# A change to a kernel

A Trainium2 kernel in Tile. Each change is traced through the code before it is run; then its result is given, and at the end why.

## The inputs

From the reference program:

~~~python
kernel_name = 'mk_xattn_seq_d4_seqx_r4_3a6ed1'
~~~

The reference program's inputs, by name, type and shape:

~~~text
x: float32 [4, 1024, 288]
ctx_1152: float32 [4, 64, 288]
mask_BxSxS2_ff0: float32 [4, 1024, 64]
L0_xattn_ln1_g: float32 [288]
L0_xattn_ln1_b: float32 [288]
L0_xattn_wq1: float32 [288, 288]
L0_xattn_bq1: float32 [288]
L0_xattn_wk1: float32 [288, 288]
L0_xattn_bk1: float32 [288]
L0_xattn_wv1: float32 [288, 288]
L0_xattn_bv1: float32 [288]
L0_xattn_wo1: float32 [288, 288]
L0_xattn_bo1: float32 [288]
L0_xattn_ln2_g: float32 [288]
L0_xattn_ln2_b: float32 [288]
L0_xattn_wq2: float32 [288, 288]
L0_xattn_bq2: float32 [288]
L0_xattn_wk2: float32 [288, 288]
L0_xattn_bk2: float32 [288]
L0_xattn_wv2: float32 [288, 288]
L0_xattn_bv2: float32 [288]
L0_xattn_wo2: float32 [288, 288]
L0_xattn_bo2: float32 [288]
L0_xattn_ln3_g: float32 [288]
L0_xattn_ln3_b: float32 [288]
L0_xattn_wfc1: float32 [1152, 288]
L0_xattn_bfc1: float32 [1152]
L0_xattn_wfc2: float32 [288, 1152]
L0_xattn_bfc2: float32 [288]
L1_xattn_Wq: float32 [288, 288]
L1_xattn_Wk: float32 [288, 288]
L1_xattn_Wv: float32 [288, 288]
L1_xattn_Wo: float32 [288, 288]
L1_xattn_Wk_vip: float32 [288, 288]
L1_xattn_Wv_vip: float32 [288, 288]
L1_xattn_Wo_vip: float32 [288, 288]
L2_xattn_ln1_g: float32 [288]
L2_xattn_ln1_b: float32 [288]
L2_xattn_Wq1: float32 [288, 288]
L2_xattn_Wk1: float32 [288, 288]
L2_xattn_Wv1: float32 [288, 288]
L2_xattn_Wo1: float32 [288, 288]
L2_xattn_bo1: float32 [288]
L2_xattn_ln2_g: float32 [288]
L2_xattn_ln2_b: float32 [288]
L2_xattn_Wq2: float32 [288, 288]
L2_xattn_Wk2: float32 [288, 288]
L2_xattn_Wv2: float32 [288, 288]
L2_xattn_Wo2: float32 [288, 288]
L2_xattn_bo2: float32 [288]
L2_xattn_ln3_g: float32 [288]
L2_xattn_ln3_b: float32 [288]
L2_xattn_Wff1: float32 [288, 2304]
L2_xattn_bff1: float32 [2304]
L2_xattn_Wff2: float32 [1152, 288]
L2_xattn_bff2: float32 [288]
L3_xattn_ln1_g: float32 [288]
L3_xattn_ln1_b: float32 [288]
L3_xattn_wq1: float32 [288, 288]
L3_xattn_bq1: float32 [288]
L3_xattn_wk1: float32 [288, 288]
L3_xattn_bk1: float32 [288]
L3_xattn_wv1: float32 [288, 288]
L3_xattn_bv1: float32 [288]
L3_xattn_wo1: float32 [288, 288]
L3_xattn_bo1: float32 [288]
L3_xattn_ln2_g: float32 [288]
L3_xattn_ln2_b: float32 [288]
L3_xattn_wq2: float32 [288, 288]
L3_xattn_bq2: float32 [288]
L3_xattn_wk2: float32 [288, 288]
L3_xattn_bk2: float32 [288]
L3_xattn_wv2: float32 [288, 288]
L3_xattn_bv2: float32 [288]
L3_xattn_wo2: float32 [288, 288]
L3_xattn_bo2: float32 [288]
L3_xattn_ln3_g: float32 [288]
L3_xattn_ln3_b: float32 [288]
L3_xattn_wfc1: float32 [1152, 288]
L3_xattn_bfc1: float32 [1152]
L3_xattn_wfc2: float32 [288, 1152]
L3_xattn_bfc2: float32 [288]
~~~

## The kernel

This version passes the check below. Parts that the changes do not touch are left out, as marked.

~~~python
import math
from contextlib import ExitStack, contextmanager
import concourse.bass as bass
import concourse.tile as tile
from concourse import mybir, bass_isa
from concourse.masks import make_identity
# ... lines 7 to 12 stand in the diff
PSUM = bass.MemoryType.PSUM
P = 128
B, S, C, H, D, T, FF = 4, 1024, 288, 16, 18, 64, 1152
NTB = S // P
NT = B * NTB
CK, NC3 = 96, 3
HP = 32
NG = 4
N_VIP = T - 4
MAGIC = 12582912.0
SCALE = 1.0 / math.sqrt(D)
class Net:
    def __init__(self, ctx, tc):
        self.tc, self.nc = tc, tc.nc
        nc = self.nc
        self.cp = ctx.enter_context(tc.tile_pool(name="const", bufs=1))
        self.wk = None
        self.sm = ctx.enter_context(tc.tile_pool(name="small", bufs=4))
        self.idf = self.cp.tile([P, P], F32, name="idf")
        make_identity(nc, self.idf)
        self.idb = self.cp.tile([P, P], BF16, name="idb")
        nc.vector.tensor_copy(self.idb, self.idf)
        self.ones = self.cp.tile([P, P], F32, name="ones")
# ... lines 36 to 38 left out
    def psum(self, name):
        with (
            self.tc.tile_pool(name=f"{name}a", bufs=3, space=PSUM) as self.pa,
            self.tc.tile_pool(name=f"{name}b", bufs=2, space=PSUM) as self.pb,
        ):
            yield
    @contextmanager
    def work(self, name, bufs=2):
        outer = self.wk
        with self.tc.tile_pool(name=name, bufs=bufs) as self.wk:
            yield
        self.wk = outer
    def ps2(self):
        return self.pa.tile([P, 2, 512], F32, tag="A", name="ps2")
    def ps1(self, dt=F32):
        return self.pb.tile([P, 512 if dt == F32 else 1024], dt, tag="B", name="ps1")
    def tmp(self, n, tag, dt=F32):
        return self.wk.tile([P, n], dt, tag=tag, name=tag)
    def stat(self, shape, tag):
        return self.sm.tile(shape, F32, tag=tag, name=tag)
    def load_bc(self, pool, vec, n, name):
        t = pool.tile([P, n], F32, name=name)
        self.nc.gpsimd.dma_start(t, vec.partition_broadcast(P))
        return t
    def load_w(self, pool, w, n, name, p=CK):
        t = pool.tile([p, w.shape[0] // p, n], F32, name=name)
        self.nc.sync.dma_start(t, w.rearrange("(c p) o -> p c o", p=p))
        return t
    def ln_stats(self, b, eps):
        nc = self.nc
        st = self.stat([P, NTB, 6], "st")
        mv = self.stat([P, NTB, 2], "mv")
        for j in range(NTB):
            nc.vector.bn_stats(st[:, j, :], self.x[:, b * NTB + j, :])
            nc.vector.bn_aggr(mv[:, j, :], st[:, j, :])
        ve = self.stat([P, NTB], "ve")
        nc.vector.tensor_scalar(ve, mv[:, :, 1], eps, None, ALU.add)
        y = self.stat([P, NTB], "lny")
        nc.scalar.activation(y, ve, AF.Ln)
        nc.scalar.activation(y, y, AF.Exp, scale=-0.5)
        t = self.stat([P, NTB], "lnt")
        nc.vector.tensor_tensor(t, y, y, ALU.mult)
        nc.vector.tensor_tensor(t, t, ve, ALU.mult)
        nc.vector.tensor_scalar(t, t, -0.5, 1.5, ALU.mult, ALU.add)
        rstd = self.stat([P, NTB], "rstd")
        nc.vector.tensor_tensor(rstd, y, t, ALU.mult)
        return mv, rstd
    def ln_apply(self, b, j, stats, g, beta):
        nc = self.nc
        mv, rstd = stats
        h = self.tmp(C, "h")
        nc.vector.tensor_scalar(
            h, self.x[:, b * NTB + j, :], mv[:, j, 0:1], rstd[:, j : j + 1], ALU.subtract, ALU.mult
        )
        nc.gpsimd.tensor_tensor(h, h, g, ALU.mult)
        nc.gpsimd.tensor_tensor(h, h, beta, ALU.add)
        return h
    def transpose_f32(self, dst, src, width, n):
        nc = self.nc
        for c0 in range(0, n, 4):
# ... lines 99 to 109 left out
    def quant(self, h, n, width):
        nc = self.nc
        kc = n // width
        am = self.stat([P, 1], "am")
        nc.vector.tensor_reduce(am, h, AX.X, ALU.max, apply_absolute_value=True)
        sc = self.stat([P, 1], "sc")
        nc.vector.tensor_scalar(sc, am, 1.0 / 127.0, 1e-8, ALU.mult, ALU.add)
        rs = self.stat([P, 1], "rs")
        nc.vector.reciprocal(rs, sc)
        t = self.tmp(n, f"qa{n}")
        nc.vector.tensor_scalar(t, h, rs, MAGIC, ALU.mult, ALU.add)
        q = self.tmp(n, f"qb{n}", BF16)
        nc.vector.tensor_scalar(q, t, MAGIC, None, ALU.subtract)
        qT = self.wk.tile([width, kc, P], BF16, tag=f"qT{n}", name="qT")
        for c0 in range(0, kc, 5):
            m = min(5, kc - c0)
            ps = self.ps1(BF16)
            for c in range(m):
                nc.tensor.transpose(
                    ps[:width, c * P : (c + 1) * P],
                    q[:, (c0 + c) * width : (c0 + c + 1) * width],
                    self.idb,
                )
            nc.scalar.copy(
                qT[:, c0 : c0 + m, :], ps[:width, : m * P].rearrange("p (c t) -> p c t", t=P)
            )
        return qT, sc
    def qweight(self, pool, n_out, n_in, width, name):
        w = {
            "n": n_out,
            "T": pool.tile([width, n_in // width, n_out + 1], BF16, name=f"{name}T"),
            "zw": pool.tile([P, n_out], F32, name=f"{name}zw"),
            "nsw": pool.tile([P, n_out], F32, name=f"{name}nsw"),
            "b": pool.tile([P, n_out], F32, name=f"{name}b"),
        }
        self.nc.gpsimd.memset(w["T"][:, :, n_out : n_out + 1], 1.0)
        return w
    def quant_weight(self, pool, w, wd, bias, col0=0):
        nc = self.nc
        n_out, n_in = wd.shape
        oc = n_out // CK
        width, kc, _ = w["T"].shape
        nc.gpsimd.dma_start(w["b"][:, col0 : col0 + n_out], bias.partition_broadcast(P))
        wn = pool.tile([CK, oc, n_in], F32, tag=f"wn{oc}", name="wn")
        nc.sync.dma_start(wn, wd.rearrange("(c p) i -> p c i", p=CK))
        mx = self.sm.tile([CK, oc], F32, tag="wmx", name="wmx")
        mn = self.sm.tile([CK, oc], F32, tag="wmn", name="wmn")
        nc.vector.tensor_reduce(mx, wn, AX.X, ALU.max)
        nc.vector.tensor_reduce(mn, wn, AX.X, ALU.min)
        sw = self.sm.tile([CK, oc], F32, tag="wsw", name="wsw")
        nc.vector.tensor_tensor(sw, mx, mn, ALU.subtract)
        nc.vector.tensor_scalar(sw, sw, 1.0 / 255.0, 1e-8, ALU.mult, ALU.add)
        rsw = self.sm.tile([CK, oc], F32, tag="wrsw", name="wrsw")
# ... lines 163 to 168 left out
            t = self.wk.tile([CK, n_in], F32, tag=f"wt{n_in}", name="wt")
            nc.vector.tensor_scalar(t, wn[:, c, :], rsw[:, c : c + 1], MAGIC, ALU.mult, ALU.add)
            nc.vector.tensor_scalar(t, t, MAGIC, zw[:, c : c + 1], ALU.subtract, ALU.add)
            q = self.wk.tile([CK, n_in], BF16, tag=f"wq{n_in}", name="wq")
# ... lines 173 to 192 left out
                    col = self.wk.tile([CK, P], F32, tag="col", name="col")
# ... lines 194 to 205 left out
    def mm(self, out, lhs, rhs, c0, c1):
        kc = lhs.shape[1]
        for k in range(kc):
            self.nc.tensor.matmul(
                out, lhsT=lhs[:, k, :], rhs=rhs[:, k, c0:c1], start=(k == 0), stop=(k == kc - 1)
            )
    def dequant(self, acc, qsum, sc, w, c0, c1, tag):
        nc = self.nc
        n = c1 - c0
        t = self.tmp(n, tag)
        zw, nsw, tv = w["zw"][:, c0:c1], w["nsw"][:, c0:c1], t
        if len(acc.shape) == 3:
            m = acc.shape[2]
            zw, nsw, tv = (v.rearrange("p (a n) -> p a n", n=m) for v in (zw, nsw, tv))
        nc.vector.scalar_tensor_tensor(tv, zw, qsum, acc, ALU.mult, ALU.subtract)
        nc.vector.scalar_tensor_tensor(tv, tv, sc, nsw, ALU.mult, ALU.mult)
        return t
    def qlinear_residual(self, qT, sc, w, t):
        nc = self.nc
        ps = self.ps1()
        self.mm(ps[:, : C + 1], qT, w["T"], 0, C + 1)
        y = self.dequant(ps[:, :C], ps[:, C : C + 1], sc, w, 0, C, "y")
        nc.gpsimd.tensor_tensor(y, y, w["b"], ALU.add)
        nc.gpsimd.tensor_tensor(self.x[:, t, :], self.x[:, t, :], y, ALU.add)
# ... lines 230 to 232 left out
        ps = self.ps2()
# ... lines 234 to 244 left out
        for pr in range(2):
# ... lines 246 to 274 left out
        ps = self.ps1()
# ... lines 276 to 280 left out
    def pad_tile(self, pool, name, one=False):
# ... lines 282 to 288 left out
    def load_ctx(self, pool, ctxT):
        t = pool.tile([CK, NC3, B, 2, T], F32, name="ctx")
        for r in range(2):
            for c in range(NC3):
                self.nc.sync.dma_start(
                    t[:, c, :, r, :],
                    ctxT[c * CK : (c + 1) * CK, :].rearrange("p (b k) -> p b k", b=B),
                )
        return t
    def ctx_keys_T(self, kbd, pairs, bias=None):
# ... lines 299 to 327 left out
        ps = self.ps2()
# ... lines 329 to 362 left out
    def heads(self, ap):
        return ap.rearrange("p (h d) -> p h d", d=D)
    def per_head(self, ap, n):
        return ap.unsqueeze(2).to_broadcast([P, H, n])
    def quant_block(self, L, w, ctxT, mask, out=None):
# ... lines 368 to 370 left out
    def quant_self(self, L, w):
        tc, nc = self.tc, self.nc
        with tc.tile_pool(name=f"{L}aw", bufs=1) as wp, tc.tile_pool(name=f"{L}at", bufs=1) as at:
# ... lines 374 to 381 left out
            with tc.tile_pool(name=f"{L}ep", bufs=3) as ep, self.work(f"{L}ak"):
# ... lines 383 to 390 left out
    def quant_ctx(self, L, w, ctxT, mask):
        tc, nc = self.tc, self.nc
        with ExitStack() as es:
            wp = es.enter_context(tc.tile_pool(name=f"{L}cw", bufs=1))
            ct = es.enter_context(tc.tile_pool(name=f"{L}ct", bufs=1))
# ... lines 396 to 399 left out
            msk = ct.tile([P, NT, T], F32, name="msk")
# ... lines 401 to 404 left out
            kbd = ct.tile([P, B, NG, 4 * T], F32, name="kbd")
            vbd = ct.tile([P, B, 8, 2 * D], F32, name="vbd")
# ... lines 407 to 412 left out
                bk2 = np_.tile([P, NG], F32, name="bk2")
# ... lines 414 to 466 left out
    def quant_ff(self, L, w, out):
        tc, nc = self.tc, self.nc
        x = self.x
        with ExitStack() as es:
            wp = es.enter_context(tc.tile_pool(name=f"{L}fw", bufs=1))
# ... lines 472 to 509 left out
        stats = self.ln_stats(b, 1e-6)
# ... lines 511 to 543 left out
        for qt in range(NTB):
# ... lines 545 to 569 left out
    def vip_block(self, w, ctxT):
        tc, nc = self.tc, self.nc
        x = self.x
        with (
            tc.tile_pool(name="vw", bufs=1) as wp,
            tc.tile_pool(name="vt", bufs=2) as vt,
# ... lines 576 to 583 left out
            kbd = wp.tile([P, B, NG, 4 * T], F32, name="kbd")
# ... lines 585 to 617 left out
                    qT = vt.tile([P, NG, 512], F32, tag="qT", name="qT")
# ... lines 619 to 680 left out
        nc.vector.tensor_tensor(q["zp"], r[:, 1, :], q["rd"], ALU.mult)
        nc.vector.tensor_scalar(q["zp"], q["zp"], MAGIC, MAGIC, ALU.add, ALU.subtract)
# ... lines 683 to 688 left out
        nc.vector.tensor_reduce(nmn, src, AX.X, ALU.min, negate=True)
# ... lines 690 to 709 left out
        nc.scalar.activation(z, z, AF.Exp, scale=-1.0)
# ... lines 711 to 717 left out
        ps = self.ps1()
# ... lines 719 to 726 left out
    def fq_self_attn(self, w):
        tc, nc = self.tc, self.nc
        with ExitStack() as es:
# ... lines 730 to 735 left out
            mx = gp.tile([P, NT, 3], F32, name="mx")
            nmn = gp.tile([P, NT, 3], F32, name="nmn")
            with tc.tile_pool(name="f1w", bufs=1) as wp, tc.tile_pool(name="f1n", bufs=2) as np_:
# ... lines 739 to 759 left out
            sums = gp.tile([P, NT, H], F32, name="sums")
# ... lines 761 to 767 left out
                qT = at.tile([P, NG, S], F32, tag="qT", name="qT")
# ... lines 769 to 816 left out
            r = gp.tile([P, NT * H], F32, name="rs")
# ... lines 818 to 847 left out
    def fq_ctx_attn(self, w, ctxT):
        tc, nc = self.tc, self.nc
        with ExitStack() as es:
# ... lines 851 to 856 left out
            mx = gp.tile([P, NT, 1], F32, name="mx")
            nmn = gp.tile([P, NT, 1], F32, name="nmn")
            kbd = gp.tile([P, B, NG, 4 * T], F32, name="kbd")
            vbd = gp.tile([P, B, 8, 2 * D], BF16, name="vbd")
# ... lines 861 to 893 left out
                    nc.vector.tensor_scalar(yv, yv, MAGIC, kq["zp"][:, 1:2], ALU.subtract, ALU.add)
                    nc.vector.tensor_scalar(yv, yv, 0.0, 255.0, ALU.max, ALU.min)
                    self.values_bd(vbd, yv, b)
            with tc.tile_pool(name="f2w", bufs=1) as wp:
# ... lines 898 to 915 left out
            sums = gp.tile([P, NT, H], F32, name="sums")
# ... lines 917 to 935 left out
            r = gp.tile([P, NT * H], F32, name="rs")
# ... lines 937 to 953 left out
                nc.vector.tensor_scalar(ssum, ssum, kq["zp"][:, 1:2], None, ALU.mult)
# ... lines 955 to 963 left out
    def fq_ff(self, w):
# ... lines 965 to 967 left out
        with (
            tc.tile_pool(name="f3w", bufs=1) as wp,
            tc.tile_pool(name="f3t", bufs=2) as ft,
            self.work("f3k"),
        ):
            g3 = self.load_bc(wp, w["ln3_g"], C, "g3")
            b3 = self.load_bc(wp, w["ln3_b"], C, "b3")
            w1 = self.load_w(wp, w["Wff1"], 2 * FF, "w1")
            w2 = self.load_w(wp, w["Wff2"], C, "w2", p=P)
# ... lines 977 to 979 left out
            for b in range(B):
                stats = self.ln_stats(b, 1e-5)
                for hf in range(2):
                    hT = ft.tile([CK, NC3, 512], F32, tag="hT", name="hT")
# ... lines 984 to 1005 left out
                    for j in range(4):
                        t = b * NTB + hf * 4 + j
                        ps = self.ps1()
                        self.mm(ps[:, :C], u[:, :, j * P : (j + 1) * P], w2, 0, C)
                        nc.vector.tensor_tensor(x[:, t, :], x[:, t, :], ps[:, :C], ALU.add)
                        nc.gpsimd.tensor_tensor(x[:, t, :], x[:, t, :], bf2, ALU.add)
class General(Net):
    def __init__(self, net):
        self.tc, self.nc, self.wk = net.tc, net.nc, None
        for k in ("cp", "sm", "idf", "idb", "ones", "x"):
            setattr(self, k, getattr(net, k))
class Fast(Net):
# ... lines 1018 to 1024 stand in the diff
    def psum_attn(self, name):
# ... lines 1026 to 1041 stand in the diff
        nc.vector.tensor_reduce(s, self.bad, AX.X, ALU.max)
        al = self.cp.tile([P, 1], F32, name="bada")
        nc.gpsimd.partition_all_reduce(al, s, P, bass_isa.ReduceOp.max)
# ... lines 1045 to 1062 stand in the diff
                v = at.tile([P, NTB, H, HP], F32, name="v")
                nc.gpsimd.memset(v, 0.0)
                nc.gpsimd.memset(v[:, :, :, D : D + 1], 1.0)
                rs = at.tile([P, NT, H, 1], F32, name="rs")
                for b in range(B):
# ... lines 1068 to 1091 stand in the diff
                nc.gpsimd.tensor_tensor(
                    dst, self.heads(y[:, cols]), self.heads(wqkv["b"][:, cols]), ALU.add
# ... lines 1094 to 1099 stand in the diff
        items = [
            (g, qh, kt, i)
            for g in range(NG)
            for qh in range(2)
            for kt in range(NTB)
# ... lines 1105 to 1107 left out
        while items:
# ... lines 1109 to 1112 left out
        def values(st, e):
            for j, (g, qh, kt, i) in enumerate(st):
# ... lines 1115 to 1127 left out
        for s, st in enumerate(sets):
# ... lines 1129 to 1133 left out
            for j, (g, qh, kt, i) in enumerate(st):
# ... lines 1135 to 1140 left out
                )
            e = ep.tile([P, 4, 512], F32, tag="e", name="e")
            nc.scalar.activation(e[:, :n, :], ps[:, :n, :], AF.Exp, scale=SCALE)
            late.append((st, e))
            if len(late) > 2:
# ... lines 1146 to 1176 stand in the diff
            pool = lambda name, bufs, **k: es.enter_context(tc.tile_pool(name=name, bufs=bufs, **k))
            gp, dr = pool("f1g", 1), pool("f1d", 1, space=bass.MemoryType.DRAM)
            es.enter_context(self.work("f1k"))
            wo = gp.tile([P, NG, C], F32, name="wo")
            nc.sync.dma_start(wo, w["Wo1p"].rearrange("(g p) o -> p g o", p=P))
            bo = self.load_bc(gp, w["bo1"], C, "bo")
            raw = [dr.tile([P, NTB, 3 * C], F32, name=f"raw{b}") for b in range(B)]
            mx = gp.tile([P, NT, 3], F32, name="mx")
            nmn = gp.tile([P, NT, 3], F32, name="nmn")
            with tc.tile_pool(name="f1w", bufs=1) as wp, tc.tile_pool(name="f1n", bufs=2) as np_:
                g1 = self.load_bc(wp, w["ln1_g"], C, "g1")
                b1 = self.load_bc(wp, w["ln1_b"], C, "b1")
                wqkv = self.load_w(wp, w["Wqkv1"], 3 * C, "wqkv")
                for b in range(B):
                    stats = self.ln_stats(b, 1e-5)
                    for j in range(NTB):
                        t = b * NTB + j
                        h = self.ln_apply(b, j, stats, g1, b1)
                        hT = self.wk.tile([CK, NC3, P], F32, tag="aT", name="aT")
                        self.transpose_f32(hT, h, CK, NC3)
                        ps = self.ps2()
                        for n in range(2):
                            self.mm(ps[:, n, :432], hT, wqkv, n * 432, (n + 1) * 432)
                        y = np_.tile([P, 3 * C], F32, tag="y3", name="y3")
                        nc.scalar.copy(y.rearrange("p (a n) -> p a n", a=2), ps[:, :, :432])
                        self.min_max(mx[:, t, :], nmn[:, t, :], y.rearrange("p (m n) -> p m n", m=3))
# ... lines 1203 to 1209 stand in the diff
            nc.vector.reciprocal(rstep, step)
            mi = gp.tile([P, NT, H], F32, name="mi")
            sums = gp.tile([P, NT, H], F32, name="sums")
            qk = gp.tile([P, B, 2, NG, S], BF16, name="qk")
            v = gp.tile([P, NT, C + HP - D], BF16, name="v")
            nc.gpsimd.memset(v[:, :, C:], 0.0)
            with tc.tile_pool(name="f1l", bufs=3) as ld, tc.tile_pool(name="f1a", bufs=1) as at:
                pads = [at.tile([P, 2, H, HP], BF16, name=f"pads{n}") for n in range(3)]
# ... lines 1218 to 1243 left out
            with tc.tile_pool(name="f1e", bufs=3) as ep:
                for b in range(B):
                    for g in range(NG):
                        for qt in range(NTB):
                            t = b * NTB + qt
                            for i in range(4):
                                h = 4 * g + i
                                sc = self.scores_qk(qk[:, b, 0], qk[:, b, 1], g, qt, i)
                                nc.vector.tensor_reduce(
                                    mi[:, t, h : h + 1], sc, AX.X, ALU.max
                                )
                                e = ep.tile([P, S], BF16, tag="eb", name="eb")
                                nc.scalar.activation(
                                    e, sc, AF.Exp, scale=step, accum_out=sums[:, t, h : h + 1]
                                )
# ... lines 1259 to 1265 stand in the diff
            u = flat(mi)
            nc.vector.memset(u, 0.0)
            self.log_shift(gp, u, flat(sums), pd, "ls")
            nc.vector.tensor_scalar(u, u, rstep, None, ALU.mult)
            parts = gp.tile([P, 3, NT * H], BF16, name="parts")
            for k in range(3):
                nc.vector.tensor_copy(parts[:, k, :], u)
                if k < 2:
                    nc.vector.tensor_tensor(u, u, parts[:, k, :], ALU.subtract)
            pv = gp.tile([P, 1], F32, name="pv")
            nc.vector.tensor_tensor(pv, pd, q["d"][:, 2:3], ALU.mult)
            nc.vector.tensor_scalar(wo, wo, pv, None, ALU.mult)
            at, ep = pool("f1o", 1), pool("f1p", 3)
            spads = [at.tile([P, H, HP], BF16, name=f"spad{n}") for n in range(2)]
            for sp in spads:
                nc.gpsimd.memset(sp, 0.0)
            for b in range(B):
# ... lines 1283 to 1300 left out
                oT = at.tile([P, NG, S], F32, tag="oT", name="oT")
                self.attend_levels(ep, qk[:, b, 0], qk[:, b, 1], v, b, oT, step)
                for j in range(NTB):
                    ps = self.ps1()
                    self.mm(ps[:, :C], oT[:, :, j * P : (j + 1) * P], wo, 0, C)
                    xt = self.x[:, b * NTB + j, :]
                    nc.vector.tensor_tensor(xt, xt, ps[:, :C], ALU.add)
    def attend_levels(self, ep, qT, kT, v, b, oT, step):
# ... lines 1309 to 1327 left out
        for g in range(NG):
            for qh in range(2):
                for kt in range(NTB):
                    for pr in range(2):
# ... lines 1332 to 1345 left out
                        late.append((g, qh, kt, pr, eb))
                        if len(late) > 2:
                            values(*late.pop(0))
        for st in late:
            values(*st)
@with_exitstack
def tile_blocks(ctx: ExitStack, tc: tile.TileContext, a: dict, out: bass.AP):
    net = Fast(ctx, tc)
    xin = a["x"].rearrange("(t p) c -> p t c", p=P)
    def own(prefix):
        return {k[len(prefix) :]: v for k, v in a.items() if k.startswith(prefix)}
    def load_x():
        for b in range(B):
            tiles = slice(b * NTB, (b + 1) * NTB)
# ... lines 1360 to 1372 stand in the diff
    with tc.If(again > 0):
        gen = General(net)
        load_x()
        with gen.psum("psg"):
            gen.quant_block("gL0", own("L0_"), a["ctxT"], a["mask"])
            gen.vip_block(own("L1_"), a["ctxT"])
            gen.fq_block(own("L2_"), a["ctxT"])
            gen.quant_block("gL3", own("L3_"), a["ctxT"], a["mask"], out)
def _layouts(inputs):
    import numpy as np
    i = {k: np.asarray(v) for k, v in inputs.items()}
    def pad_heads(wT):
        full = np.zeros((wT.shape[0], H, HP), wT.dtype)
        full[:, :, :D] = wT.reshape(-1, H, D)
        return full.reshape(-1, H * HP)
    a = {
        "x": i["x"].reshape(B * S, C),
        "ctxT": i["ctx_1152"].reshape(B * T, C).T,
        "mask": i["mask_BxSxS2_ff0"],
    }
    for L in ("L0", "L3"):
        w = {k[len(L) + 7 :]: v for k, v in i.items() if k.startswith(f"{L}_xattn_")}
# ... lines 1395 to 1400 stand in the diff
        a[f"L1_{k}"] = pad_heads(w[k].T)
    for k in ("Wv", "Wv_vip", "Wo", "Wo_vip"):
        a[f"L1_{k}"] = w[k].T
    w = {k[len("L2_xattn_") :]: v for k, v in i.items() if k.startswith("L2_xattn_")}
    w["Wqkv1"] = np.concatenate([w.pop("Wq1"), w.pop("Wk1"), w.pop("Wv1")], axis=1)
    w["Wkv2"] = np.concatenate([w.pop("Wk2"), w.pop("Wv2")], axis=1)
    w["Wo1p"] = pad_heads(w["Wo1"].T).T
    w["bff1"] = w["bff1"].reshape(2 * FF // P, P).T
# ... lines 1409 to 1425 left out
~~~

## The check

Each version is built for the chip and then run in the instruction-level simulator with its race detector on. The run must end, and the outputs must be finite and agree with the reference within bounds. A version can fail by a data race, a semaphore race, a deadlock, NaN or inf, wrong values, a read of memory that it has not written, or a refusal by the build. The simulator fills memory that was never written with NaN and refuses most reads of bytes that still belong to an earlier tile. Tile gives a tile its slot at its first write; tiles of one tag take their slots in the order in which the code first writes them, while other ready work may be reordered; a deadlock over slots is found when the kernel is built. The race detector takes semaphore waits and drains, with what follows from them, as order. Queue order serves between TensorE's matmuls and transposes, except in the row-tile case below; on another engine it does not order a compute instruction's write after an earlier compute instruction's read, whatever the distance. It also counts as data races, when nothing orders them, two engines on one PSUM bank and 32-partition quadrant, reads included; two matmuls from different row tiles of one tiling mode into one bank and quadrant; and two Pool instructions in which different Q7 cores both read or both write the same 16 partitions, the cores being counted from each operand's start partition. A wait on an engine's compute instruction covers its earlier compute instructions. Most reads of SBUF or PSUM bytes last written under another tensor's name are refused, padding included.

## Change 1, to the kernel above

~~~diff
--- before.py
+++ after.py
@@ -7,6 +7,7 @@
 from concourse._compat import with_exitstack
 F32 = mybir.dt.float32
 BF16 = mybir.dt.bfloat16
+I32 = mybir.dt.int32
 AF = mybir.ActivationFunctionType
 ALU = mybir.AluOpType
 AX = mybir.AxisListType
@@ -1018,7 +1019,7 @@
     R_MIN, R_MAX = 1e-30, 1e25
     def __init__(self, ctx, tc):
         super().__init__(ctx, tc)
-        self.bad = self.cp.tile([P, 4], F32, name="bad")
+        self.bad = self.cp.tile([P, 32], F32, name="bad")
         self.n_bad = 0
         self.nc.vector.memset(self.bad, 0.0)
     @contextmanager
@@ -1026,16 +1027,6 @@
         pool = lambda n: self.tc.tile_pool(name=f"{name}{n}", bufs=1, space=PSUM)
         with pool("s4") as p4, pool("s3") as p3, pool("acc") as pc:
             yield p4, p3, pc
-    def watch(self, pool, r, name):
-        nc = self.nc
-        ext = pool.tile([P, 2], F32, name=name)
-        nc.vector.tensor_reduce(ext[:, 0:1], r, AX.X, ALU.max)
-        nc.vector.tensor_reduce(ext[:, 1:2], r, AX.X, ALU.min)
-        nc.vector.tensor_scalar(ext[:, 0:1], ext[:, 0:1], self.R_MAX, None, ALU.is_gt)
-        nc.vector.tensor_scalar(ext[:, 1:2], ext[:, 1:2], self.R_MIN, None, ALU.is_lt)
-        n = self.n_bad
-        self.n_bad += 1
-        nc.vector.tensor_tensor(self.bad[:, n : n + 1], ext[:, 0:1], ext[:, 1:2], ALU.max)
     def verdict(self):
         nc = self.nc
         s = self.cp.tile([P, 1], F32, name="bads")
@@ -1045,18 +1036,211 @@
         fl = self.cp.tile([1, 1], mybir.dt.int32, name="badi")
         nc.vector.tensor_copy(fl, al[0:1, :])
         return nc.values_load(fl[0:1, 0:1])
+    @contextmanager
+    def psum8(self, name):
+        with self.tc.tile_pool(name=f"{name}p", bufs=8, space=PSUM) as self.pb:
+            yield
+    def watch_range(self, lo, hi, t, name):
+        nc = self.nc
+        p = t.shape[0]
+        ext = self.sm.tile([p, 2], F32, tag="ext", name=name)
+        nc.vector.tensor_reduce(ext[:, 0:1], t, AX.X, ALU.max)
+        nc.vector.tensor_reduce(ext[:, 1:2], t, AX.X, ALU.min)
+        nc.vector.tensor_scalar(ext[:, 0:1], ext[:, 0:1], hi, None, ALU.is_gt)
+        nc.vector.tensor_scalar(ext[:, 1:2], ext[:, 1:2], lo, None, ALU.is_lt)
+        n = self.n_bad
+        self.n_bad += 1
+        nc.vector.tensor_tensor(self.bad[:p, n : n + 1], ext[:, 0:1], ext[:, 1:2], ALU.max)
+    def norm_stats(self, b, eps):
+        nc = self.nc
+        st = self.stat([P, NTB, 6], "st")
+        mv = self.stat([P, NTB, 2], "mv")
+        for j in range(NTB):
+            nc.vector.bn_stats(st[:, j, :], self.x[:, b * NTB + j, :])
+            nc.vector.bn_aggr(mv[:, j, :], st[:, j, :])
+        ve = self.stat([P, NTB], "ve")
+        nc.vector.tensor_scalar(ve, mv[:, :, 1], eps, None, ALU.add)
+        y = self.stat([P, NTB], "lny")
+        yi = y.bitcast(I32)
+        nc.vector.tensor_scalar(yi, ve.bitcast(I32), 1, None, ALU.logical_shift_right)
+        nc.vector.tensor_scalar(yi, yi, -1.0, float(0x5F3759DF), ALU.mult, ALU.add)
+        for k in range(3):
+            t = self.stat([P, NTB], "lnt")
+            nc.vector.scalar_tensor_tensor(t, ve, -0.5, y, ALU.mult, ALU.mult)
+            nc.vector.tensor_tensor(t, t, y, ALU.mult)
+            rstd = self.stat([P, NTB], f"rstd{k}")
+            nc.vector.scalar_tensor_tensor(rstd, t, 1.5, y, ALU.add, ALU.mult)
+            y = rstd
+        nmr = self.stat([P, NTB], "nmr")
+        nc.vector.scalar_tensor_tensor(nmr, mv[:, :, 0], -1.0, rstd, ALU.mult, ALU.mult)
+        return rstd, nmr
+    def norm_apply(self, h, t, stats, g, beta):
+        nc = self.nc
+        rstd, nmr = stats
+        j = t % NTB
+        nc.scalar.activation(
+            h, self.x[:, t, :], AF.Identity, bias=nmr[:, j : j + 1], scale=rstd[:, j : j + 1]
+        )
+        nc.gpsimd.tensor_tensor(h, h, g, ALU.mult)
+        nc.gpsimd.tensor_tensor(h, h, beta, ALU.add)
+    def levels_T(self, h, width, tag):
+        nc = self.nc
+        _, m, n = h.shape
+        kc = n // width
+        sc = self.stat([P, m], f"sc{tag}")
+        nc.vector.tensor_reduce(sc, h, AX.X, ALU.max, apply_absolute_value=True)
+        nc.vector.tensor_scalar(sc, sc, 1.0 / 127.0, 1e-8, ALU.mult, ALU.add)
+        rs = self.stat([P, m], f"rs{tag}")
+        nc.vector.reciprocal(rs, sc)
+        q = self.wk.tile([P, m, n], BF16, tag=f"q{tag}", name="q")
+        for j in range(m):
+            t = self.tmp(n, f"qt{tag}")
+            nc.vector.tensor_scalar(t, h[:, j, :], rs[:, j : j + 1], MAGIC, ALU.mult, ALU.add)
+            nc.vector.tensor_scalar(q[:, j, :], t, MAGIC, None, ALU.subtract)
+        qT = self.wk.tile([width, kc, m * P], BF16, tag=f"qT{tag}", name="qT")
+        blocks = [(j, c) for j in range(m) for c in range(kc)]
+        per = 1024 // P // kc * kc if kc < 8 else 8
+        while blocks:
+            now, blocks = blocks[:per], blocks[per:]
+            ps = self.ps1(BF16)
+            for k, (j, c) in enumerate(now):
+                nc.tensor.transpose(
+                    ps[:width, k * P : (k + 1) * P], q[:, j, c * width : (c + 1) * width], self.idb
+                )
+            k = 0
+            while k < len(now):
+                j, c = now[k]
+                r = min(kc - c, len(now) - k)
+                if c == 0 and r == kc:
+                    nt = (len(now) - k) // kc
+                    nc.scalar.copy(
+                        qT[:, :, j * P : (j + nt) * P].rearrange("p c (a t) -> p a c t", a=nt),
+                        ps[:width, k * P : (k + nt * kc) * P].rearrange(
+                            "p (a c t) -> p a c t", a=nt, c=kc
+                        ),
+                    )
+                    k += nt * kc
+                else:
+                    nc.scalar.copy(
+                        qT[:, c : c + r, j * P : (j + 1) * P],
+                        ps[:width, k * P : (k + r) * P].rearrange("p (c t) -> p c t", c=r),
+                    )
+                    k += r
+        return qT, sc
+    def level_weight(self, pool, np_, parts, n_in, width, name, p=CK, spread=True):
+        nc = self.nc
+        n_out = sum(wd.shape[0] for wd, _ in parts)
+        kc = n_in // width
+        w = {"T": pool.tile([width, kc, n_out], BF16, name=f"{name}T")}
+        if spread:
+            w["sw"] = pool.tile([P, n_out], F32, name=f"{name}sw")
+            w["b"] = pool.tile([P, n_out], F32, name=f"{name}b")
+        col0 = 0
+        for wd, bias in parts:
+            no = wd.shape[0]
+            oc = no // p
+            if spread:
+                nc.gpsimd.dma_start(w["b"][:, col0 : col0 + no], bias.partition_broadcast(P))
+            wn = np_.tile([p, oc, n_in], F32, tag=f"wn{oc}", name="wn")
+            nc.sync.dma_start(wn, wd.rearrange("(c p) i -> p c i", p=p))
+            mx = self.sm.tile([p, oc], F32, tag="wmx", name="wmx")
+            mn = self.sm.tile([p, oc], F32, tag="wmn", name="wmn")
+            nc.vector.tensor_reduce(mx, wn, AX.X, ALU.max)
+            nc.vector.tensor_reduce(mn, wn, AX.X, ALU.min)
+            sw = (self.sm if spread else pool).tile([p, oc], F32, tag=f"wsw{oc}", name="wsw")
+            nc.vector.tensor_tensor(sw, mx, mn, ALU.subtract)
+            nc.vector.tensor_scalar(sw, sw, 1.0 / 255.0, 1e-8, ALU.mult, ALU.add)
+            rsw = self.sm.tile([p, oc], F32, tag="wrsw", name="wrsw")
+            nc.vector.reciprocal(rsw, sw)
+            lo = self.sm.tile([p, oc], F32, tag="wlo", name="wlo")
+            nc.vector.tensor_tensor(lo, mn, rsw, ALU.mult)
+            nc.vector.tensor_scalar(lo, lo, -1.0, MAGIC, ALU.mult, ALU.add)
+            nc.vector.tensor_scalar(lo, lo, MAGIC, -1.0, ALU.subtract, ALU.mult)
+            hi = self.sm.tile([p, oc], F32, tag="whi", name="whi")
+            nc.vector.tensor_scalar(hi, lo, 255.0, None, ALU.add)
+            self.watch_range(-256.0, 1.0, lo, "wext")
+            for c in range(oc):
+                t = self.wk.tile([p, n_in], F32, tag=f"wt{n_in}", name="wt")
+                nc.vector.tensor_scalar(t, wn[:, c, :], rsw[:, c : c + 1], MAGIC, ALU.mult, ALU.add)
+                nc.vector.tensor_scalar(t, t, MAGIC, lo[:, c : c + 1], ALU.subtract, ALU.max)
+                q = self.wk.tile([p, n_in], BF16, tag=f"wq{n_in}", name="wq")
+                nc.vector.tensor_scalar(q, t, hi[:, c : c + 1], None, ALU.min)
+                for k0 in range(0, kc, 8):
+                    m = min(8, kc - k0)
+                    ps = self.ps1(BF16)
+                    for k in range(m):
+                        nc.tensor.transpose(
+                            ps[:width, k * p : (k + 1) * p],
+                            q[:, (k0 + k) * width : (k0 + k + 1) * width],
+                            self.idb[:p, :p],
+                        )
+                    o0 = col0 + c * p
+                    nc.scalar.copy(
+                        w["T"][:, k0 : k0 + m, o0 : o0 + p],
+                        ps[:width, : m * p].rearrange("p (k o) -> p k o", o=p),
+                    )
+            if not spread:
+                w["sw"] = sw
+                return w
+            for c0 in range(0, oc, 4):
+                m = min(4, oc - c0)
+                ps = self.ps1()
+                for c in range(m):
+                    col = self.wk.tile([p, P], F32, tag="col", name="col")
+                    nc.vector.tensor_scalar(
+                        col, self.ones[:p, :], sw[:, c0 + c : c0 + c + 1], None, ALU.mult
+                    )
+                    nc.tensor.matmul(
+                        ps[:, c * p : (c + 1) * p],
+                        lhsT=col,
+                        rhs=self.idf[:p, :p],
+                        start=True,
+                        stop=True,
+                    )
+                o0 = col0 + c0 * p
+                nc.scalar.copy(w["sw"][:, o0 : o0 + m * p], ps[:, : m * p])
+            col0 += no
+        return w
+    def level_residual(self, qT, sc, w, t, j):
+        nc = self.nc
+        ps = self.ps1()
+        self.mm(ps[:, :C], qT[:, :, j * P : (j + 1) * P], w["T"], 0, C)
+        y = self.tmp(C, "y")
+        nc.vector.scalar_tensor_tensor(y, ps[:, :C], sc[:, j : j + 1], w["sw"], ALU.mult, ALU.mult)
+        nc.gpsimd.tensor_tensor(self.x[:, t, :], self.x[:, t, :], y, ALU.add)
+    def add_bias(self, t, bias):
+        xt = self.x[:, t, :]
+        self.nc.gpsimd.tensor_tensor(xt, xt, bias, ALU.add)
+    def heads_out(self, t0, m, oT, rs, wo):
+        nc = self.nc
+        a = self.wk.tile([P, m, C], F32, tag="a", name="a")
+        for j in range(m):
+            ps = self.ps1()
+            for g in range(NG):
+                nc.tensor.transpose(
+                    ps[:, g * P : (g + 1) * P], oT[:, g, j * P : (j + 1) * P], self.idf
+                )
+            o = ps.rearrange("p (h d) -> p h d", d=HP)
+            r = rs[:, t0 + j]
+            nc.vector.reciprocal(r, o[:, :, D : D + 1])
+            nc.vector.tensor_tensor(
+                self.heads(a[:, j, :]), o[:, :, :D], r.to_broadcast([P, H, D]), ALU.mult
+            )
+            self.add_bias(t0 + j, wo["b"])
+        qT, sc = self.levels_T(a, CK, "o")
+        for j in range(m):
+            self.level_residual(qT, sc, wo, t0 + j, j)
     def quant_self(self, L, w):
         tc, nc = self.tc, self.nc
         with tc.tile_pool(name=f"{L}aw", bufs=1) as wp, tc.tile_pool(name=f"{L}at", bufs=1) as at:
-            with self.psum(f"{L}w"):
+            with self.psum8(f"{L}w"):
                 g1 = self.load_bc(wp, w["ln1_g"], C, "g1")
                 b1 = self.load_bc(wp, w["ln1_b"], C, "b1")
-                wqkv = self.qweight(wp, 3 * C, C, CK, "wqkv")
-                wo = self.qweight(wp, C, C, CK, "wo")
                 with tc.tile_pool(name=f"{L}an", bufs=2) as np_, self.work(f"{L}anw"):
-                    for n, k in enumerate("qkv"):
-                        self.quant_weight(np_, wqkv, w[f"w{k}1"], w[f"b{k}1"], n * C)
-                    self.quant_weight(np_, wo, w["wo1"], w["bo1"])
+                    wqkv = self.level_weight(
+                        wp, np_, [(w[f"w{k}1"], w[f"b{k}1"]) for k in "qkv"], C, CK, "wqkv"
+                    )
+                    wo = self.level_weight(wp, np_, [(w["wo1"], w["bo1"])], C, CK, "wo")
             with tc.tile_pool(name=f"{L}ep", bufs=4) as ep, self.work(f"{L}ak"):
                 qpads = [self.pad_tile(at, f"qpad{n}") for n in range(2)]
                 kpads = [self.pad_tile(at, f"kpad{n}") for n in range(2)]
@@ -1068,24 +1252,45 @@
                     qT = at.tile([P, NG, S], F32, tag="qT", name="qT")
                     kT = at.tile([P, NG, S], F32, tag="kT", name="kT")
                     oT = at.tile([P, NG, S], F32, tag="oT", name="oT")
-                    with self.psum(f"{L}p{b}"):
+                    with self.psum8(f"{L}p{b}"):
                         self.self_operands(b, g1, b1, wqkv, qpads, kpads, qT, kT, v)
                     with self.psum_attn(f"{L}x{b}") as pools:
                         self.attend(ep, pools, qT, kT, v, oT)
-                    with self.psum(f"{L}o{b}"):
-                        for j in range(NTB):
-                            self.self_out(b * NTB + j, j, oT, rs, wo)
-                self.watch(at, rs.rearrange("p t h o -> p (t h o)"), "wt")
+                    with self.psum8(f"{L}o{b}"):
+                        for j in range(0, NTB, 2):
+                            self.heads_out(
+                                b * NTB + j, 2, oT[:, :, j * P : (j + 2) * P], rs, wo
+                            )
+                self.watch_range(
+                    self.R_MIN, self.R_MAX, rs.rearrange("p t h o -> p (t h o)"), "wt"
+                )
     def self_operands(self, b, g1, b1, wqkv, qpads, kpads, qT, kT, v):
         nc = self.nc
-        stats = self.ln_stats(b, 1e-6)
+        stats = self.norm_stats(b, 1e-6)
         for j in range(NTB):
-            h = self.ln_apply(b, j, stats, g1, b1)
-            hT, sc = self.quant(h, C, CK)
-            ps = self.ps2()
-            self.mm(ps[:, 1, :433], hT, wqkv["T"], 432, 865)
-            self.mm(ps[:, 0, :432], hT, wqkv["T"], 0, 432)
-            y = self.dequant(ps[:, :, :432], ps[:, 1, 432:433], sc, wqkv, 0, 864, "yqkv")
+            if j % 2 == 0:
+                h = self.wk.tile([P, 2, C], F32, tag="h", name="h")
+                for n in range(2):
+                    self.norm_apply(h[:, n, :], b * NTB + j + n, stats, g1, b1)
+                hT, sc = self.levels_T(h, CK, "i")
+            y = self.tmp(3 * C, "yqkv")
+            for n in range(2):
+                ps = self.ps1()
+                self.mm(
+                    ps[:, :432],
+                    hT[:, :, j % 2 * P : (j % 2 + 1) * P],
+                    wqkv["T"],
+                    n * 432,
+                    (n + 1) * 432,
+                )
+                nc.vector.scalar_tensor_tensor(
+                    y[:, n * 432 : (n + 1) * 432],
+                    ps[:, :432],
+                    sc[:, j % 2 : j % 2 + 1],
+                    wqkv["sw"][:, n * 432 : (n + 1) * 432],
+                    ALU.mult,
+                    ALU.mult,
+                )
             qp, kp = qpads[j % 2], kpads[j % 2]
             for n, dst in enumerate((qp[:, :, :D], kp[:, :, :D], v[:, j, :, :D])):
                 cols = slice(n * C, (n + 1) * C)
@@ -1094,6 +1299,199 @@
                 )
             self.groups_T(qT[:, :, j * P : (j + 1) * P], qp)
             self.groups_T(kT[:, :, j * P : (j + 1) * P], kp)
+    def quant_ctx(self, L, w, ctxT, mask):
+        tc, nc = self.tc, self.nc
+        with ExitStack() as es:
+            wp = es.enter_context(tc.tile_pool(name=f"{L}cw", bufs=1))
+            g2 = self.load_bc(wp, w["ln2_g"], C, "g2")
+            b2 = self.load_bc(wp, w["ln2_b"], C, "b2")
+            kbd = wp.tile([P, B, NG, 2 * T], F32, name="kbd")
+            vbd = wp.tile([P, B, 8, 2, HP], F32, name="vbd")
+            nc.gpsimd.memset(kbd, 0.0)
+            nc.gpsimd.memset(vbd, 0.0)
+            kb = wp.tile([P, B, 8], F32, name="kb")
+            rs = wp.tile([P, NT, H, 1], F32, name="rs")
+            with tc.tile_pool(name=f"{L}cn", bufs=2) as np_, self.work(f"{L}cnw"):
+                msk = np_.tile([P, NT, T], F32, name="msk")
+                for b in range(B):
+                    nc.sync.dma_start(
+                        msk[:, b * NTB : (b + 1) * NTB, :],
+                        mask[b].rearrange("(t p) k -> p t k", p=P),
+                    )
+                self.watch_range(0.0, 0.0, msk.rearrange("p t k -> p (t k)"), "mext")
+                wq = self.level_weight(
+                    wp, np_, [(w["wq2p"], None)], C, CK, "wq2", p=P, spread=False
+                )
+                bq2 = np_.tile([P, NG], F32, name="bq2")
+                nc.sync.dma_start(bq2, w["bq2p"])
+                wo = self.level_weight(wp, np_, [(w["wo2"], w["bo2"])], C, CK, "wo2")
+                ctx = self.load_ctx(np_, ctxT)
+                wk2 = self.load_w(np_, w["wk2"], NG * P, "wk2")
+                bk2 = np_.tile([P, NG], F32, name="bk2")
+                nc.sync.dma_start(bk2, w["bk2"])
+                wv2 = self.load_w(np_, w["wv2"], C, "wv2")
+                bv2 = self.load_bc(np_, w["bv2"], C, "bv2")
+                self.pair_keys(kbd, ctx, wk2, bk2)
+                ps = self.ps1()
+                for b in range(B):
+                    for g in range(NG):
+                        for pr in range(2):
+                            rows = slice(pr * 64, (pr + 1) * 64)
+                            n = b * 8 + 2 * g + pr
+                            nc.tensor.matmul(
+                                ps[:, n : n + 1],
+                                lhsT=kbd[rows, b, g, :],
+                                rhs=bq2[rows, g : g + 1],
+                                start=True,
+                                stop=True,
+                            )
+                nc.vector.tensor_scalar(
+                    kb.rearrange("p b n -> p (b n)"), ps[:, : B * 8], SCALE, None, ALU.mult
+                )
+                for g in range(NG):
+                    nc.vector.tensor_scalar(
+                        kbd[:, :, g, :], kbd[:, :, g, :], wq["sw"][:, g : g + 1], None, ALU.mult
+                    )
+                for b in range(B):
+                    ps = self.ps1()
+                    self.mm(ps[:, :C], ctx[:, :, b].rearrange("p c r k -> p c (r k)"), wv2, 0, C)
+                    for r in range(2):
+                        rows = slice(r * T, (r + 1) * T)
+                        v = lambda ap: ap[rows].rearrange("p (j r d) -> p j r d", r=2, d=D)[:, :, r]
+                        nc.vector.tensor_tensor(
+                            vbd[rows, b, :, r, :D], v(ps[:, :C]), v(bv2), ALU.add
+                        )
+                        nc.vector.memset(vbd[rows, b, :, r, D : D + 1], 1.0)
+            es.enter_context(self.work(f"{L}ck"))
+            for b in range(B):
+                stats = self.norm_stats(b, 1e-5)
+                for hf in range(2):
+                    t0 = b * NTB + hf * 4
+                    h = self.wk.tile([P, 4, C], F32, tag="h", name="h")
+                    for j in range(4):
+                        self.norm_apply(h[:, j, :], t0 + j, stats, g2, b2)
+                    hT, sc = self.levels_T(h, CK, "i")
+                    srep = self.over_tokens(sc)
+                    qT = self.wk.tile([P, NG, 512], F32, tag="qTc", name="qTc")
+                    oT = self.wk.tile([P, NG, 512], F32, tag="oTc", name="oTc")
+                    for g in range(NG):
+                        ps = self.ps1()
+                        for k in range(NC3):
+                            nc.tensor.matmul(
+                                ps,
+                                lhsT=wq["T"][:, k, g * P : (g + 1) * P],
+                                rhs=hT[:, k, :],
+                                start=(k == 0),
+                                stop=(k == NC3 - 1),
+                            )
+                        nc.vector.tensor_tensor(qT[:, g, :], ps, srep, ALU.mult)
+                    for g in range(NG):
+                        e = self.wk.tile([P, 2, 512], F32, tag="ec", name="ec", bufs=4)
+                        for pr in range(2):
+                            rows = slice(pr * 64, (pr + 1) * 64)
+                            ps = self.ps1()
+                            nc.tensor.matmul(
+                                ps,
+                                lhsT=kbd[rows, b, g, :],
+                                rhs=qT[rows, g, :],
+                                start=True,
+                                stop=True,
+                            )
+                            n = 2 * g + pr
+                            nc.scalar.activation(
+                                e[:, pr, :], ps, AF.Exp, bias=kb[:, b, n : n + 1], scale=SCALE
+                            )
+                        ps = self.ps1()
+                        for pr in range(2):
+                            nc.tensor.matmul(
+                                ps[pr * 64 : (pr + 1) * 64, :],
+                                lhsT=vbd[:, b, 2 * g + pr].rearrange("p r d -> p (r d)"),
+                                rhs=e[:, pr, :],
+                                start=True,
+                                stop=True,
+                            )
+                        nc.scalar.copy(oT[:, g, :], ps)
+                    self.heads_out(t0, 4, oT, rs, wo)
+            self.watch_range(self.R_MIN, self.R_MAX, rs.rearrange("p t h o -> p (t h o)"), "wt")
+    def over_tokens(self, sc):
+        nc = self.nc
+        m = sc.shape[1]
+        ps = self.ps1()
+        for j in range(m):
+            col = self.tmp(P, "scol")
+            nc.vector.tensor_scalar(col, self.ones, sc[:, j : j + 1], None, ALU.mult)
+            nc.tensor.matmul(
+                ps[:, j * P : (j + 1) * P], lhsT=col, rhs=self.idf, start=True, stop=True
+            )
+        srep = self.wk.tile([P, m * P], F32, tag="srep", name="srep")
+        nc.scalar.copy(srep, ps[:, : m * P])
+        return srep
+    def pair_keys(self, kbd, ctx, w, bias):
+        nc = self.nc
+        for g in range(NG):
+            ps = self.ps1()
+            for k in range(NC3):
+                nc.tensor.matmul(
+                    ps[:, : B * T].rearrange("p (b k) -> p b k", b=B),
+                    lhsT=w[:, k, g * P : (g + 1) * P],
+                    rhs=ctx[:, k, :, 0, :],
+                    start=(k == 0),
+                    stop=(k == NC3 - 1),
+                )
+            for i in range(4):
+                rows = slice(i * HP, (i + 1) * HP)
+                c0 = i % 2 * T
+                nc.vector.tensor_scalar(
+                    kbd[rows, :, g, c0 : c0 + T],
+                    ps[rows, : B * T].rearrange("p (b k) -> p b k", b=B),
+                    bias[rows, g : g + 1],
+                    None,
+                    ALU.add,
+                )
+    def quant_ff(self, L, w, out):
+        tc, nc = self.tc, self.nc
+        x = self.x
+        with ExitStack() as es:
+            wp = es.enter_context(tc.tile_pool(name=f"{L}fw", bufs=1))
+            g3 = self.load_bc(wp, w["ln3_g"], C, "g3")
+            b3 = self.load_bc(wp, w["ln3_b"], C, "b3")
+            with tc.tile_pool(name=f"{L}fn", bufs=1) as np_, self.work(f"{L}fnw"):
+                w1 = self.level_weight(wp, np_, [(w["wfc1"], w["bfc1"])], C, CK, "wfc1")
+                w2 = self.level_weight(wp, np_, [(w["wfc2"], w["bfc2"])], FF, P, "wfc2")
+            es.enter_context(self.work(f"{L}fk", 3))
+            for b in range(B):
+                stats = self.norm_stats(b, 1e-5)
+                for j0 in range(0, NTB, 2):
+                    t0 = b * NTB + j0
+                    h = self.wk.tile([P, 2, C], F32, tag="h", name="h")
+                    for j in range(2):
+                        self.norm_apply(h[:, j, :], t0 + j, stats, g3, b3)
+                    hT, sc = self.levels_T(h, CK, "i")
+                    ff = self.wk.tile([P, 2, FF], F32, tag="ff", name="ff")
+                    for j in range(2):
+                        self.add_bias(t0 + j, w2["b"])
+                        for n in range(3):
+                            cols = slice(n * 384, (n + 1) * 384)
+                            ps = self.ps1()
+                            self.mm(
+                                ps[:, :384],
+                                hT[:, :, j * P : (j + 1) * P],
+                                w1["T"],
+                                n * 384,
+                                (n + 1) * 384,
+                            )
+                            nc.vector.scalar_tensor_tensor(
+                                ff[:, j, cols], ps[:, :384], sc[:, j : j + 1], w1["sw"][:, cols],
+                                ALU.mult, ALU.mult,
+                            )
+                        nc.gpsimd.tensor_tensor(ff[:, j, :], ff[:, j, :], w1["b"], ALU.add)
+                        nc.scalar.activation(ff[:, j, :], ff[:, j, :], AF.Gelu)
+                    fT, fc = self.levels_T(ff, P, "f")
+                    for j in range(2):
+                        t = t0 + j
+                        self.level_residual(fT, fc, w2, t, j)
+                        if out is not None:
+                            nc.sync.dma_start(out[t * P : (t + 1) * P, :], x[:, t, :])
     def attend(self, ep, pools, qT, kT, v, oT):
         nc = self.nc
         p4, p3, pc = pools
@@ -1146,31 +1544,6 @@
                 values(*late.pop(0))
         for st in late:
             values(*st)
-    def self_out(self, t, j, oT, rs, wo):
-        nc = self.nc
-        ps = self.ps1()
-        for g in range(NG):
-            nc.tensor.transpose(
-                ps[:, g * P : (g + 1) * P], oT[:, g, j * P : (j + 1) * P], self.idf
-            )
-        o = ps.rearrange("p (h d) -> p h d", d=HP)
-        nc.vector.reciprocal(rs[:, t], o[:, :, D : D + 1])
-        a = self.tmp(C, "a")
-        nc.vector.tensor_tensor(
-            self.heads(a), o[:, :, :D], rs[:, t].to_broadcast([P, H, D]), ALU.mult
-        )
-        qT, sc = self.quant(a, C, CK)
-        self.qlinear_residual(qT, sc, wo, t)
-    def watch_levels(self, zp):
-        nc = self.nc
-        ext = self.sm.tile([P, 2], F32, tag="zext", name="zext")
-        nc.vector.tensor_reduce(ext[:, 0:1], zp, AX.X, ALU.max)
-        nc.vector.tensor_reduce(ext[:, 1:2], zp, AX.X, ALU.min)
-        nc.vector.tensor_scalar(ext[:, 0:1], ext[:, 0:1], 255.5, None, ALU.is_gt)
-        nc.vector.tensor_scalar(ext[:, 1:2], ext[:, 1:2], -0.5, None, ALU.is_lt)
-        n = self.n_bad
-        self.n_bad += 1
-        nc.vector.tensor_tensor(self.bad[:, n : n + 1], ext[:, 0:1], ext[:, 1:2], ALU.max)
     def fq_self_attn(self, w):
         tc, nc = self.tc, self.nc
         with ExitStack() as es:
@@ -1203,7 +1576,7 @@
                         nc.sync.dma_start(raw[b][:, j, :], y)
                         nc.gpsimd.tensor_tensor(self.x[:, t, :], self.x[:, t, :], bo, ALU.add)
             q = self.global_params(gp, mx, nmn, "gq")
-            self.watch_levels(q["zp"])
+            self.watch_range(-0.5, 255.5, q["zp"], "zext")
             step = gp.tile([P, 1], F32, name="step")
             nc.vector.tensor_scalar(step, q["d"][:, 0:1], q["d"][:, 1:2], SCALE, ALU.mult, ALU.mult)
             rstep = gp.tile([P, 1], F32, name="rstep")
@@ -1259,7 +1632,7 @@
             flat = lambda ap: ap.rearrange("p t h -> p (t h)")
             r = gp.tile([P, NT * H], F32, name="rs")
             nc.vector.reciprocal(r, flat(sums))
-            self.watch(gp, r, "wr")
+            self.watch_range(self.R_MIN, self.R_MAX, r, "wr")
             nc.scalar.activation(flat(mi), flat(mi), AF.Exp, scale=step)
             nc.vector.tensor_tensor(r, r, flat(mi), ALU.mult)
             pd = self.prob_params(gp, r, "pd")
@@ -1360,13 +1733,14 @@
             tc.nc.sync.dma_start(net.x[:, tiles, :], xin[:, tiles, :])
     load_x()
     net.quant_self("L0", own("L0_"))
-    with net.psum("ps0"):
+    with net.psum8("ps0"):
         net.quant_ctx("L0", own("L0_"), a["ctxT"], a["mask"])
         net.quant_ff("L0", own("L0_"), None)
+    with net.psum("ps1"):
         net.vip_block(own("L1_"), a["ctxT"])
         net.fq_block(own("L2_"), a["ctxT"])
     net.quant_self("L3", own("L3_"))
-    with net.psum("ps3"):
+    with net.psum8("ps3"):
         net.quant_ctx("L3", own("L3_"), a["ctxT"], a["mask"])
         net.quant_ff("L3", own("L3_"), out)
     again = net.verdict()
@@ -1395,6 +1769,8 @@
         w["wk2"] = pad_heads(w["wk2"].T)
         w["bk2"] = pad_heads(w["bk2"][None, :]).reshape(NG, P).T
         w["wv2"] = w["wv2"].T
+        w["wq2p"] = pad_heads(w["wq2"].T).T
+        w["bq2p"] = pad_heads(w["bq2"][None, :]).reshape(NG, P).T
         a |= {f"{L}_{k}": v for k, v in w.items()}
     w = {k[len("L1_xattn_") :]: v for k, v in i.items() if k.startswith("L1_xattn_")}
     for k in ("Wq", "Wk", "Wk_vip"):
~~~

### Trace

1. Hunks in order.
- `I32` is added. `self.bad` grows from [P,4] to [P,32]; `watch` is removed.
- `psum8` is a PSUM pool with `bufs=8`, tag "B", one bank per `ps1` tile; it sets only `self.pb`.
- `watch_range` is added: tag "ext", writes `bad[:p, n]`.
- `norm_stats` and `norm_apply` are added: bit-trick rsqrt, ScalarE Identity with pointer scale and bias.
- `levels_T` and `level_weight` are added: bf16 transposes into `ps1(BF16)`, tags `q*`, `qT*`, `wn{oc}`, `wsw{oc}`.
- `level_residual`, `add_bias`, `heads_out` are added; `quant_self` and `self_operands` move to the new helpers.
- `quant_ctx`, `over_tokens`, `pair_keys`, `quant_ff` are new in `Fast`: `kbd` [P,B,NG,128], `vbd` [P,B,8,2,32], `kb`, matmuls on partition halves.
- `self_out` and `watch_levels` are removed, with their callers changed.
- `tile_blocks` splits the PSUM scopes into `psum8("ps0")`, `psum("ps1")`, `psum8("ps3")`.
- `_layouts` adds `wq2p` [512,288] and `bq2p` [128,4].

2. Does `bad` hold every column? Per quantised layer: `quant_self` 3+1 weights plus "wt" = 5; `quant_ctx` "mext", `wq2`, `wo2`, "wt" = 4; `quant_ff` 2. That is 11 per layer, 22 for two, plus "zext" and "wr" = 24, under 32. With p=96, partitions 96..127 keep `memset(self.bad, 0.0)`.

3. Are eight banks free, and is `pa` needed? `with self.psum8(f"{L}p{b}")` closes before `psum_attn` opens, and "ps0" closes before "ps1". The new code calls only `ps1`. The body of `groups_T` is left out, so its pool is not visible.

4. `norm_stats`. The shift is an integer op on int32 views. The next line, `tensor_scalar(yi, yi, -1.0, float(0x5F3759DF), ALU.mult, ALU.add)`, computes in fp32: values near 1.6e9 round to 128 units, a relative seed error near 1.5e-5. Each trip forms t = -0.5·ve·y², then (t+1.5)·y, which is Newton's step; three trips from 3.4% reach fp32 precision. Tag "lnt" takes three tiles per call from four slots, each released after its `rstd`. `nmr` = -mean·rstd gives (x-mean)·rstd.

5. `levels_T` indices. For kc=3, `per` = 8//3·3 = 6. With m=2 one trip has 6 blocks, nt=2, 768 of 1024 columns. With m=4 the second trip starts at j=2 and writes `qT` columns 256..511. For kc=9, `per` = 8, 18 blocks: trip one copies c 0..7 of j=0; trip two copies (0,8) with r=1, then j=1 c 0..6 with r=7; trip three copies c 7..8. All of `qT` is written, and every transpose starts on an even column.

6. `level_weight` arithmetic. `lo` = -round(-mn/sw) = -zw and `hi` = 255-zw, so q = clamp(round(w/sw)+zw, 0, 255) - zw, an integer that bf16 holds exactly while `watch_range(-256.0, 1.0, lo, "wext")` stays clear. The largest PSUM use is `wfc2`: k0=0, m=8, p=96, 768 columns. The spread matmuls each have `start=True` on disjoint columns and nothing accumulates. All use 96 rows from partition 0, one row tile. With `spread=False`, `sw` lives in `wp` and survives to its read.

7. SBUF in `quant_ctx` setup, per partition. `wp`: `kbd` 8192, `vbd` 8192, `rs` 2048, `g2`/`b2` 2304, weights about 7200, near 28 KiB. `np_` at two slots: `msk` 16384, `wn4` 9216, `wn3` 6912, `ctx` 12288, `wk2` 12288, `wv2` 6912, `bv2` 2304, `bq2` and `bk2`, near 66 KiB. `x` is 32·288·4 = 36864. The sum is near 130 KiB, far below 208. `quant_ff` work at three slots is about 30 KiB each, 90 KiB, plus 23 KiB of weights and `x`: it fits.

8. `pair_keys`. Head i of group g sits on partitions 32i..32i+31 and goes to columns `i % 2 * T`. So rows 0..63 hold heads 0 and 1 block-diagonally, rows 64..127 heads 2 and 3; the off blocks come from `nc.gpsimd.memset(kbd, 0.0)`. The pointer `bias[rows]` starts in the quadrant of its output. No unwritten byte is read.

9. The `kb` matmuls. One tile, `ps = self.ps1()`, is taken before the three loops, so all 32 matmuls write one bank.
- b=0, g=0, pr=0: `lhsT=kbd[rows, b, g, :]` on partitions 0..63, K=64, M=128, `rhs=bq2[rows, g : g + 1]`, output `ps[:, 0:1]`, quadrants 0..3. Row tile 0.
- b=0, g=0, pr=1: operands on partitions 64..127, output `ps[:, 1:2]`, the same bank and quadrants. Row tile 64.
- b=2, g=1: n = 18 and 19, the same alternation. Last trip: n = 30 and 31.
The Trainium skill, "TensorE: Matmul & The Clock Gate", states that the row position follows the operands' start partition and that matmuls in distinct row groups run concurrently. The Trainium skill, "PSUM — Partial Sum Buffer", states that different row tiles cannot use one bank at the same time, that software must synchronise them, and that narrow outputs of 1 to 2 columns give silently wrong sums.

10. Does anything order the pair? Both are TensorE instructions, consecutive in the loop, with no other engine's instruction between them. Their waits are on producers of their inputs: the VectorE writes of `kbd` and the DMA of `bq2`. The pr=1 matmul's wait on the writes to `kbd[64:128]` follows from the `pair_keys` matmuls, which precede the pr=0 matmul and do not cover it. The first reader, `tensor_scalar(kb..., ps[:, : B * 8], SCALE, ...)`, comes after all 32. Tile gives two TensorE instructions queue order only, and the check does not accept queue order across row tiles. Both have the shape 64 by 128, so one tiling mode. This is the listed race: two row tiles into one bank and quadrant, first at n=0 and n=1 in L0.

11. The other halved matmuls. The score matmuls call `ps = self.ps1()` inside `for pr`, so each row tile has its own live tile and bank. The value matmuls use 128 rows and write `ps[0:64]` and `ps[64:128]`: column tiles in different quadrants. Neither repeats the fault.

12. Values of the context path. `kb` is formed from `kbd` before the scaling by `wq["sw"]`; Tile orders that VectorE write after the TensorE reads. The score is SCALE·(sw·k · level·sc) + SCALE·k·bq. `vbd[rows, b, :, r]` takes head 2j+r on partitions r·64, matching the duplicated `ctx` rows, with the ones column at D. In `heads_out`, column g·128+i·32 is head 4g+i. `add_bias` writes `x` after `norm_apply` has read it, in program order on one tile. The mask is dropped; a nonzero mask sets `bad` and the general path reruns.

13. Slots. In `quant_ctx`, `e` has four slots and `qTc`, `oTc`, `srep` two; each is released within its own half. In `heads_out` the reciprocal and the multiply both read `ps` on VectorE, one engine per bank. No cycle appears.

14. Weighing. Space, indices and arithmetic close, and no printed operand is illegal for its engine. The one fault found is in step 10: the alternating row tiles in the single `ps` of the `kb` loop. It lies on every schedule, since nothing separates the pair, and it is met in L0 `quant_ctx` before any output is compared. The forecast is a data race on that PSUM bank.

Verdict before the run: it fails with a data race (chance of passing: 10 in 100).

### Result

The version failed with a data race.

~~~text
PsumBankConflict: PSUM bank conflict (core 0): PE WRITE(ps1_5959) and the earlier PE WRITE(ps1_5959) both use PSUM bank 2, partitions 0-31, and nothing orders them: the earlier instruction is PE instruction #3534 and engine PE is only synchronized with PE instructions through #3524. PSUM collision: two Tensor Engine matmuls from different row tiles (stationary operands at SBUF partitions 0 and 64, tiling mode 64x128) write the same PSUM bank quadrant (partitions 0-127 and 0-127) without ordering. The PE array runs different row tiles of one tiling mode concurrently; on trn2 this is NRT error 1004 (PSUM_COLLISION) at 4 or more fp32 columns per matmul and silently wrong sums at 1-2 columns.
Prior Instruction I-5960 :  PE Matmult wait:S[Activation_49]>=441 out=[dt.float32@ps1_5959_set:[[512, 128], [1, 1]]] in=[dt.float32@bq2_5842_set:[[4, 64], [1, 1]], dt.float32@kbd_5755_set:[[2048, 64], [1, 128]]] start_tensor_calc=True stop_tensor_calc=True tile_size=(64, 128) tile_position=(0, 0)  update:S[PE_49]++1
Current Instruction I-5961 :  PE Matmult wait:S[DVE_49]>=828 out=[dt.float32@ps1_5959_set+1:[[512, 128], [1, 1]]] in=[dt.float32@bq2_5842_set+256:[[4, 64], [1, 1]], dt.float32@kbd_5755_set+131072:[[2048, 64], [1, 128]]] start_tensor_calc=True stop_tensor_calc=True tile_size=(64, 128) tile_position=(64, 0)  update:S[PE_49]++1
~~~

## Trying a fix

Steps 9 and 10 found it: I-5960 (`tile_position=(0, 0)`) and I-5961 (`tile_position=(64, 0)`) are n=0 and n=1, both in ps1_5959, bank 2. The repair needs one bank for each row tile; the printed score loop already has this.

~~~diff
--- before.py
+++ after.py
@@ -1333,10 +1333,10 @@
                 bv2 = self.load_bc(np_, w["bv2"], C, "bv2")
                 self.pair_keys(kbd, ctx, wk2, bk2)
-                ps = self.ps1()
-                for b in range(B):
-                    for g in range(NG):
-                        for pr in range(2):
-                            rows = slice(pr * 64, (pr + 1) * 64)
-                            n = b * 8 + 2 * g + pr
+                for pr in range(2):
+                    rows = slice(pr * 64, (pr + 1) * 64)
+                    ps = self.ps1()
+                    for b in range(B):
+                        for g in range(NG):
+                            n = b * NG + g
                             nc.tensor.matmul(
                                 ps[:, n : n + 1],
@@ -1346,7 +1346,11 @@
                                 stop=True,
                             )
-                nc.vector.tensor_scalar(
-                    kb.rearrange("p b n -> p (b n)"), ps[:, : B * 8], SCALE, None, ALU.mult
-                )
+                    nc.vector.tensor_scalar(
+                        kb.rearrange("p b (g r) -> p r b g", r=2)[:, pr],
+                        ps[:, : B * NG].rearrange("p (b g) -> p b g", g=NG),
+                        SCALE,
+                        None,
+                        ALU.mult,
+                    )
                 for g in range(NG):
                     nc.vector.tensor_scalar(
~~~

Each `ps` now receives 16 matmuls of one row tile, and two live tiles never share a bank. The two strided writes fill all 32 columns of `kb`, with `n = 2 * g + pr` unchanged for the reader. One more of eight slots is taken, and each is released after its own read. The remaining risk is a fault in later code that the stopped run did not reach, including wrong values; a pass is likely. Chance of passing: 85 in 100.

The patched version passed the check.

The pass confirms that the cause was right and that no second fault lay behind it in the simulator; the patched version was not run on a chip. The patch cures the fault: each row tile writes its own bank, and no order is added between the two groups. It gives up nothing of the change, and costs one more live bank and a second `tensor_scalar`. No other printed place needs mending.

## Why change 1 failed

The rule is in the Trainium skill, "PSUM — Partial Sum Buffer": matmuls from different row tiles of one tiling mode must not write one bank and quadrant without synchronisation, disjoint columns included. Nothing protected these lines before: the printed code before the change has no `kb` matmuls.

A chip would be harmed: the same page reports silently wrong sums for outputs of 1 to 2 columns, and these have one (not run on a chip).

The trace in hindsight. Steps 9 and 10 decided it, naming the pair n=0 and n=1 and the true cause. One clause of step 10 is false: "Their waits are on producers of their inputs". The wait printed for I-5960 is `S[Activation_49]>=441`, and ScalarE writes neither `kbd` nor `bq2` in the printed code; it is likely the release of the bank.

Step 3 left the pool of `groups_T` open, its body being left out; the patched version keeps `psum8` there and passes, which settles it for the simulator. The halved score matmuls of step 11 also stand in the patched version, protected by `ps = self.ps1()` inside `for pr`.

To carry over. When a change adds matmuls whose operands are sliced by partition, such as `kbd[rows, ...]` at 0 and 64, check where the PSUM tile is taken: matmuls from different row tiles of one tiling mode that write the same bank and quadrant need a wait or an explicit drain between them, or a bank for each row tile, even when the output columns are disjoint.
